# A change to a kernel

A Trainium2 kernel in raw Bass. Each change is traced through the code before it is run; then its result is given, and at the end why.

## The inputs

From the reference program:

~~~python
kernel_name = 'mk_adaln_attn_ffn_d1_seqx_r4_ac83b5'
~~~

The reference program's inputs, by name, type and shape:

~~~text
x: float32 [2, 1024, 256]
cond_8: float32 [2, 8]
L0_cond_W_base: float32 [256, 256]
L0_cond_b_base: float32 [256]
L0_cond_As: float32 [8, 16, 256]
L0_cond_Bs: float32 [8, 256, 16]
L0_attn_in_proj_w: float32 [1024, 256]
L0_attn_out_proj_w: float32 [256, 512]
L0_attn_conv_w_f: float32 [512, 4]
L0_attn_conv_b_f: float32 [512]
L0_attn_x_proj_w_f: float32 [48, 512]
L0_attn_dt_proj_w_f: float32 [512, 16]
L0_attn_dt_proj_b_f: float32 [512]
L0_attn_A_log_f: float32 [512, 16]
L0_attn_D_f: float32 [512]
L0_attn_conv_w_r: float32 [512, 4]
L0_attn_conv_b_r: float32 [512]
L0_attn_x_proj_w_r: float32 [48, 512]
L0_attn_dt_proj_w_r: float32 [512, 16]
L0_attn_dt_proj_b_r: float32 [512]
L0_attn_A_log_r: float32 [512, 16]
L0_attn_D_r: float32 [512]
L0_cond2_weight: float32 [8, 256, 256]
L0_cond2_mask: float32 [256, 256]
L0_cond2_bias: float32 [256]
L0_ffn_Wg: float32 [256, 8]
L0_ffn_bg: float32 [8]
L0_ffn_W1: float32 [8, 256, 1024]
L0_ffn_W2: float32 [8, 1024, 256]
L0_ffn_W3: float32 [8, 256, 1024]
~~~

## The kernel

This version passes the check below. Parts that the changes do not touch are left out, as marked.

~~~python
from contextlib import ExitStack
import numpy as np
import concourse.bass as bass
from concourse import mybir
F = mybir.dt.float32
I32 = mybir.dt.int32
U32 = mybir.dt.uint32
ALU = mybir.AluOpType
ACT = mybir.ActivationFunctionType
AX = mybir.AxisListType
NB, T, C = 2, 1024, 256
DI, NS, RK, KC = 512, 16, 16, 4
XD = RK + 2 * NS
E, H = 8, 1024
NTT = NB * T // 128
NT = (2 * NB * T + E * 127) // 128
PAD = KC - 1
NQ, NA = 2 * NB, 2 * NTT
TPB = T // 128
SL, TH = 64, T // 2
NU = NQ * SL
OWN_EVERY, OWN_AT = 4, 3
NR, ND, NH, NP, KD, LAG, EV, NW = 3, 3, 3, 3, 6, 2, 4, 3
def at(q, s):
# ... lines 25 to 32 stand in the diff
CONV_AT = {9 + 2 * m_: (0, m_, 1) for m_ in range(4)}
CONV_AT |= {i: (q_, g // 2, g % 2) for q_, slots in CONV_SLOTS.items() for g, i in enumerate(slots)}
XD_AT = {19: (0, 1), 50: (1, 0), 52: (1, 1), at(1, 38): (2, 0), at(1, 40): (2, 1), at(2, 42): (3, 0), at(2, 44): (3, 1)}
AHEAD = 8
KEEP_AT = {i + AHEAD + 1: q_ for i, (q_, h_) in XD_AT.items() if h_}
X1_AT = {0: (0, 1, 0), 1: (0, 1, 1), 56: (1, 0, 0), 57: (1, 0, 1), 59: (1, 1, 0), 60: (1, 1, 1)}
IN_AT = {5 + m_: (0, m_, 1) for m_ in range(4)}
# ... lines 40 to 57 stand in the diff
    "cf", "tli", "sh", "tl", "tend", "tst", "cmp", "eif", "eid", "bse", "pa0", "pa1", "pa2",
    "pt0", "pos0", "pt1", "pos1", "posi", "lo", "hi", "lof", "hif", "hit", "rhs", "hot0", "hot1", "hot2", "hot3",
    "inv", "tokf", "des0", "des1", "tok", "des"]
RT = {name: k + 1 for k, name in enumerate(ROUTE)}
def build(nc, d, out):
    ctx = ExitStack()
    with ctx:
        def sb(name, shape, dt=F):
            return ctx.enter_context(nc.sbuf_tensor(name, shape, dt))
        def sem(name):
            return ctx.enter_context(nc.semaphore("s_" + name))
# ... lines 69 to 79 left out
        Y = [ctx.enter_context(nc.psum_tensor(f"ps_y{j}", [128, TH], F)) for j in range(2)]
# ... lines 81 to 84 left out
        PS = Y + [DU, U] + DE + P2
        X_dram = nc.dram_tensor("X_scratch", (NB * T, C), F, kind="Internal").ap()
        bc_dram = nc.dram_tensor("bc_scratch", (NB * 2, 2 * NS, T), F, kind="Internal").ap()
        arena = sb("arena", [128, 42 * T + 8 * PAD])
        am = Arena(arena)
        X = [am.view(2, T) for _ in range(NB)]
        xp = am.view(4, T + 2 * PAD)
        xc = [am.view(4, T) for _ in range(2)]
        dt, ya = am.view(KD, TH), am.view(4, T)
        sc1, cdiag = am.view(2, TH), am.view(2, 4, 128)
# ... lines 95 to 100 stand in the diff
        first = Arena(ring.rearrange("p a b n t -> p (a b n t)"))
        asm, bst, bss, wbT = first.view(C), first.view(C), first.view(NB, C), first.view(2, C)
        ident = sb("ident", [128, 128])
        wrep = sb("wrep", [128, NB])
        wmT = sb("wmT", [128, NB, 2, C])
        bb = sb("bb", [128, 2])
        ipT = sb("ipT", [128, 2, 2 * DI])
        opT = sb("opT", [128, 4, C])
        cw = sb("cw", [128, 2, 4, KC])
        cb = sb("cb", [128, 2, 4])
        xpT = sb("xpT", [128, 2, 4, XD])
        dtT = sb("dtT", [RK, 2, DI])
        dtb = sb("dtb", [128, 2, 4])
        Al = sb("Al", [128, 2, 4, NS])
# ... lines 115 to 120 stand in the diff
        hlast = sb("hlast", [128, 4, NS])
        diag = sb("diag", [128, 4, 128])
        mx = sb("mx", [128, NTT, E])
        mi = sb("mi", [128, NTT, E], U32)
        ones_r, bias2, bgr = rows[:, 0:128], rows[:, 128:128 + C], rows[:, 128 + C:128 + C + E]
# ... lines 126 to 128 left out
        HB = [slice(0, 512), slice(512, 1024)]
# ... lines 130 to 146 left out
        eid, tok, dest = (af.view(NT).bitcast(I32) for _ in range(3))
        hot, hit, rhs = af.view(NA, 128), af.view(NA, NT), af.view(NA, 2, NT)
        inv, tokf, desf = af.view(2, NT), af.view(NT), af.view(NT)
        l_w0, l_x0, l_ip, l_w, l_w2c, l_x, l_rc = (sem("l_" + n) for n in ("w0", "x0", "ip", "w", "w2c", "x", "rc"))
        l_late = sem("l_late")
        l_dump, l_bc = sem("l_dump"), sem("l_bc")
        l_ring = [sem(f"l_ring{k}") for k in range(NR)]
        l_st = [sem(f"l_st{k}") for k in range(2 + 4)]
        l_w13 = [sem(f"l_w13_{k}") for k in range(NW)]
# ... lines 156 to 162 stand in the diff
            sem(n) for n in ("bss", "pwm", "wm", "An", "A", "dz", "pad", "gdw"))
        ac_cv0, dv_cv, ac_xc, ac_cd, ac_sp, ac_se, ac_ln, gp_dt = (
            sem(n) for n in ("cv0", "cv", "xc", "cd", "sp", "se", "ln", "dt"))
        ac_dA, dv_du, gp_du, dv_u, gp_u, dv_sA, dv_sB, ac_hl, gp_hc, pe_y = (
            sem(n) for n in ("dA", "du", "gdu", "u", "gu_", "sA", "sB", "hl", "hc", "y"))
# ... lines 168 to 174 stand in the diff
        def whole(t):
            return t[tuple(slice(None) for _ in t.shape)]
        def unit(i):
# ... lines 178 to 185 left out
        def cols_of(q, th):
            return slice(th * TH, th * TH + TH) if q % 2 == 0 else slice(T - th * TH - TH, T - th * TH)
        def nth_sum(q, th, m):
            return 8 * q + 4 * th + m + 1
        def has_x(e, q, m, h):
            if q == 0 and h == 0:
                e.wait_ge(ac_xc, m + 1)
# ... lines 193 to 202 stand in the diff
            e.wait_ge(full[p], k)
            return p
        def is_read(e, name):
            p, k = place[name]
            e.wait_ge(freed[p], k)
        blk = ctx.enter_context(nc.Block())
        @blk.tensor
        def _(e):
            def take(name, banks):
                p = min(banks, key=lambda c: taken[c])
                taken[p] = len(place) + 1
                if turns[p]:
                    e.wait_ge(freed[p], turns[p])
                turns[p] += 1
                place[name] = (p, turns[p])
                return p
            def is_free(name):
                p, k = place[name]
                e.wait_ge(freed[p], k)
            early, both_side = [0, 1, 2, 3, 6, 7], [6, 7]
            def x1(b, h, m, banks):
# ... lines 224 to 229 left out
                t.then_inc(full[p], 1)
            def in_proj(b, m, h, banks):
# ... lines 232 to 237 left out
                t.then_inc(full[p], 1)
            def x_rows(q, h, banks, ks=(0, 1, 2, 3)):
# ... lines 240 to 246 left out
                if ks[-1] == 3:
                    t.then_inc(full[p], 1)
            def conv(q, m, h, ks, banks):
# ... lines 250 to 259 left out
                if ks[-1] == KC - 1:
                    t.then_inc(full[p], 1)
            def step_width(q, th, m, banks):
                is_free(("xd", q, th))
                p = take(("dt", q, th, m), banks)
                e.matmul(PS[p][:, :], dtT[:, q % 2, m * 128:m * 128 + 128], xd[0:RK, HB[th]], start=True,
                         stop=True).then_inc(full[p], 1)
            def second_weight(b, g):
# ... lines 268 to 275 left out
                if g == E - 1:
                    t.then_inc(full[p], 1)
            def gate(b, h, m, banks):
                p = take(("z", b, h, m), banks)
                for k in range(2):
                    t = e.matmul(PS[p][:, :], ipT[:, k, DI + m * 128:DI + m * 128 + 128], X[b][:, k, HB[h]],
                                 start=(k == 0), stop=(k == 1))
                t.then_inc(full[p], 1)
            def out_block(b, h, mo, banks, ks=(0, 1, 2, 3)):
                if ks[0] == 0:
# ... lines 286 to 292 stand in the diff
                    t.then_inc(full[p], 1)
            def tile(b, i, banks):
                cols = slice(i * 128, i * 128 + 128)
                for m in range(2):
                    is_free(("o", b, i // 4, m))
                if (b, i) == (0, 4):
                    is_free(("wb", NB - 1))
                p = take(("x2", b, i), banks)
                for k in range(2):
                    e.matmul(PS[p][:, 0:C], X[b][:, k, cols], wbot[:, b, k, :], start=(k == 0), stop=False)
                e.matmul(PS[p][:, 0:C], ones_r, bias2, start=False, stop=True)
                for k in range(2):
                    t = e.transpose(PS[p][:, C + k * 128:C + k * 128 + 128], X[b][:, k, cols], ident[:, :])
                t.then_inc(full[p], 1)
            def tile_T(b, i, banks):
                sX = tile_buffers(b, i)[1]
                e.wait_ge(ac_X, TILE_NO[b, i] + 1)
                p = take(("XT", b, i), banks)
                for k in range(2):
                    t = e.transpose(PS[p][:, k * 128:k * 128 + 128], sX[:, k * 128:k * 128 + 128], ident[:, :])
                t.then_inc(full[p], 1)
            def tile_lg(b, i):
                sT, p = tile_buffers(b, i)[3], place["XT", b, i][0]
                e.wait_ge(ac_XT, TILE_NO[b, i] + 1)
                for k in range(2):
                    e.matmul(PS[p][:, 0:E], sT[:, k * 128:k * 128 + 128], wg[:, k, :], start=(k == 0), stop=False)
                e.matmul(PS[p][:, 0:E], ones_r, bgr, start=False, stop=True).then_inc(pe_lg, 1)
            def add(i):
                q, th, pr, n = unit(i)
                for j in range(2):
                    m = 2 * pr + j
# ... lines 324 to 330 stand in the diff
                                 stop=False).then_inc(pe_D, 1)
                    if n == 5 + j and q % 2:
                        e.wait_ge(ac_ev, nth_sum(q - 1, 1 - th, m))
                        e.matmul(Y[j][:, :], ident[:, :], ya[:, m, cols_of(q, th)], start=False, stop=False)
# ... lines 335 to 339 left out
                t.then_inc(pe_y, 1)
            e.wait_ge(l_w0, W0)
# ... lines 342 to 348 left out
            e.wait_ge(l_x0, WX)
# ... lines 350 to 356 left out
            e.wait_ge(l_w, W1)
# ... lines 358 to 365 left out
            e.wait_ge(l_late, WL)
            early_turns.extend(turns)
            taken[:] = [0] * 8
            for p in range(2):
                e.wait_ge(freed[p], turns[p])
            def side_work(i):
                side = both_side
# ... lines 373 to 380 left out
                if i in XD_AT:
                    x_rows(*XD_AT[i], side, (0, 1))
                if i - 1 in XD_AT:
                    x_rows(*XD_AT[i - 1], side, (2, 3))
                if i in X1_AT:
                    x1(*X1_AT[i], side)
                if i in IN_AT:
# ... lines 388 to 393 stand in the diff
                    out_block(*OUT_AT[i - 1], side, (2, 3))
                if i in TILE_AT:
                    tile(*TILE_AT[i], side)
                if i - 2 in TILE_AT:
# ... lines 398 to 425 stand in the diff
                             stop=True)
            mf = mm.rearrange("p a e -> p (a e)")
            e.wait_ge(dv_rt, RT["mm"])
# ... lines 429 to 436 stand in the diff
                    e.wait_ge(dv_rt, RT[f"hot{c // 8}"])
                t = e.matmul(PS[4][:, 0:2 * NT], hot[:, c, :], rhs[:, c, :, :].rearrange("p w i -> p (w i)"),
                             start=(c == 0), stop=(c == NA - 1))
            t.then_inc(pe_inv, 1)
            warm(4)
            def tx(i):
# ... lines 443 to 445 left out
                else:
                    e.wait_ge(dv_rt, RT["inv"])
# ... lines 448 to 483 left out
        def _(e):
            def x1(b, h):
                for m in range(2):
# ... lines 487 to 489 left out
                    e.activation(X[b][:, m, HB[h]], PS[p][:, :], ACT.Identity, bias=bb[:, m:m + 1]).then_inc(freed[p], 1)
            def in_proj(b, m, h):
# ... lines 492 to 495 left out
                e.activation(xp[:, m, PAD + h * 512:PAD + h * 512 + 512], PS[p][:, :], ACT.Copy).then_inc(freed[p], 1)
# ... lines 497 to 500 left out
            def first_silu(m):
                e.wait_ge(dv_cv, 3 * (m + 1))
                e.activation(xc[0][:, m, HB[0]], xc[0][:, m, HB[0]], ACT.Silu).then_inc(ac_xc, 1)
# ... lines 504 to 509 left out
            def silu(q, m, h):
# ... lines 511 to 516 left out
                e.activation(xc[q % 2][:, m, HB[1 - h if q % 2 else h]], x, ACT.Silu,
                             bias=cb[:, q % 2, m:m + 1]).then_inc(freed[p], 1)
            def x_rows(q, h):
# ... lines 520 to 524 left out
                e.activation(xd[:, HB[h]], PS[p][0:XD, :], ACT.Copy).then_inc(freed[p], 1)
            def step_width(q, th, m):
# ... lines 527 to 531 left out
                bias = dtb[:, q % 2, m:m + 1]
                e.activation(dt[:, width_at(q, th, m), :], PS[p][:, :], ACT.Relu, bias=bias).then_inc(ac_sp, 1)
                if k >= 2:
                    e.wait_ge(gp_dt, k - 1)
                e.activation(sc1[:, m % 2, :], PS[p][:, :], ACT.Abs, bias=bias).then_inc(freed[p], 1)
            def step_exp(q, th, pr):
                for j in range(2):
                    is_read(e, ("dt", q, th, 2 * pr + j))
                    e.activation(sc1[:, j, :], sc1[:, j, :], ACT.Exp, scale=-1.0).then_inc(ac_se, 1)
            def step_ln(q, th, pr):
                for j in range(2):
                    k = 8 * q + 4 * th + 2 * pr + j
                    e.wait_ge(ac_se, k + 1)
# ... lines 545 to 551 stand in the diff
                    e.wait_ge(gp_dt, 8 * q + 4 * th + 2 * pr + 2)
                if i < 2:
                    is_read(e, ("wb", i))
                for j in (1, 0):
                    m = 2 * pr + j
                    if j and i >= 2:
                        e.wait_ge(dv_sA, i - 1)
# ... lines 559 to 569 left out
            def keep_last(i):
# ... lines 571 to 573 left out
                e.activation(hlast[:, 2 * pr + j:2 * pr + 2, n], hh[:, i % NH, j:2, TH - 1], ACT.Copy).then_inc(ac_hl, 1)
            def evac(i):
                q, th, pr, n = unit(i)
                e.wait_ge(pe_y, i + 1)
                if q == 0 and th == 0:
                    is_full(e, ("wb", NB - 1))
                elif q == 2:
                    for mo in range(2):
                        is_full(e, ("o", 0, 0, mo))
                for j in range(2):
                    e.activation(ya[:, 2 * pr + j, cols_of(q, th)], Y[j][:, ::-1], ACT.Copy).then_inc(ac_ev, 1)
            def tile(b, i):
                st, sX, sB, sT = tile_buffers(b, i)
                p = is_full(e, ("x2", b, i))
                if st < 2 and TILE_NO[b, i] >= 2:
                    e.wait_ge(l_st[st], 32 * (TILE_NO[b, i] // 2))
                e.activation(sX, PS[p][:, 0:C], ACT.Copy).then_inc(ac_X, 1)
            def tile_T(b, i):
                st, sX, sB, sT = tile_buffers(b, i)
                p = is_full(e, ("XT", b, i))
                if st < 2 and TILE_NO[b, i] >= 2:
                    e.wait_ge(pe_lg, TILE_NO[b, i] - 1)
                e.activation(sT, PS[p][:, 0:C], ACT.Copy).then_inc(ac_XT, 1)
            e.wait_ge(l_x0, WX)
            x1(0, 0)
            e.wait_ge(l_w, W1)
# ... lines 600 to 613 left out
                conv_diag(0, m)
            e.wait_ge(dv_An, 1)
            for i in range(NU):
# ... lines 617 to 623 stand in the diff
                        q, th, pr = STEP_AT[i - 2 - w]
                        step_width(q, th, 2 * pr + w)
                if i - 4 in STEP_AT:
# ... lines 627 to 642 left out
                if i - 2 in IN_AT:
                    in_proj(*IN_AT[i - 2])
                if i - 2 in GATE_AT and i - 1 not in GATE_AT:
# ... lines 646 to 664 stand in the diff
                    e.wait_ge(pe_gu, 4 * (i - 2) + 4)
                e.activation(xsT[:, i % 2, :, :].rearrange("p k t -> p (k t)"), PS[4][:, 0:C], ACT.Copy).then_inc(ac_xT, 1)
            def silu_gu(i, c):
# ... lines 668 to 670 left out
                e.activation(sg[:, c, :], PS[c][:, :], ACT.Silu).then_inc(ac_sg, 1)
            def y_out(i):
# ... lines 673 to 675 left out
                e.activation(yo[:, i % 3, :], PS[7][:, 0:C], ACT.Copy).then_inc(ac_yo, 1)
# ... lines 677 to 686 left out
        def _(e):
            def first_conv(m, k):
# ... lines 689 to 693 left out
                e.scalar_tensor_tensor(acc, xp[:, m, k:k + TH], cw[:, 0, m, k:k + 1], acc, ALU.mult,
                                       ALU.add).then_inc(dv_cv, 1)
            def second_weights(b):
                p = is_full(e, ("wb", b))
                e.tensor_tensor(wbot[:, b, :, :].rearrange("p k o -> p (k o)"), X[1][:, 0, 0:512], PS[p][:, :],
                                ALU.mult).then_inc(freed[p], 1)
            def du(i):
# ... lines 701 to 705 left out
                e.tensor_tensor(DU[:, :], dt[:, width_at(q, th, 2 * pr), :], xc[q % 2][:, 2 * pr, HB[th]],
                                ALU.mult).then_inc(dv_du, 1)
            def u(i):
# ... lines 709 to 715 left out
                e.tensor_tensor(U[:, :], DU[:, :], ring[:, turn % NR, 0, i % 2, :], ALU.mult).then_inc(dv_u, 1)
            def scans(i):
# ... lines 718 to 727 left out
                e.tensor_tensor_scan(hh[:, i % NH, 1, :], DE[i % 2][:, :], uA[:, i // 2 % 2, i % 2, :],
                                     hlast[:, 2 * pr + 1, n:n + 1] if th else 0.0, ALU.mult, ALU.add).then_inc(dv_sA, 1)
                e.wait_ge(dv_u, i + 1)
                e.tensor_tensor_scan(U[:, :] if own(i) else hh[:, i % NH, 0, :], dA[:, i % ND, :], U[:, :],
                                     hlast[:, 2 * pr, n:n + 1] if th else 0.0, ALU.mult, ALU.add).then_inc(dv_sB, 1)
            def own_product(i):
# ... lines 734 to 736 left out
                if th == 0:
                    e.tensor_copy(hlast[:, 2 * pr, n:n + 1], U[:, TH - 1:TH]).then_inc(dv_hl, 1)
                if i >= NP:
                    e.wait_ge(pe_y, i - NP + 1)
                e.tensor_tensor(hc[:, i % NP, 0, :], U[:, :], ring[:, turn % NR, 1, i % 2, :], ALU.mult).then_inc(dv_hc, 1)
            def gated(b, h, m):
                p = place["z", b, h, m][0]
# ... lines 744 to 749 stand in the diff
                e.tensor_tensor(X[b][:, mo, HB[h]], PS[p][:, :], X[b][:, mo, HB[h]], ALU.add).then_inc(freed[p], 1)
            def tile(b, i):
                st, sX, sB, sT = tile_buffers(b, i)
                p = place["x2", b, i][0]
                e.wait_ge(ac_X, TILE_NO[b, i] + 1)
                if st < 2 and TILE_NO[b, i] >= 2:
                    e.wait_ge(l_st[st], 32 * (TILE_NO[b, i] // 2))
                e.tensor_tensor(sB, PS[p][:, C:2 * C], sX, ALU.add).then_inc(freed[p], 1)
            def tile_top(b, i):
                tt = b * TPB + i
                p = place["XT", b, i][0]
                e.wait_ge(pe_lg, TILE_NO[b, i] + 1)
                e.max(mx[:, tt, :], PS[p][:, 0:E]).then_inc(dv_mx, 1)
                e.wait_ge(dv_mx, TILE_NO[b, i] + 1)
                e.max_index(mi[:, tt, :], mx[:, tt, :], PS[p][:, 0:E]).then_inc(freed[p], 1)
            def small_work(i):
                if i in YG_AT:
                    gated(*YG_AT[i])
                if i - 2 in OUT_AT:
                    out_block(*OUT_AT[i - 2])
                if i - 2 in TILE_AT:
# ... lines 771 to 776 stand in the diff
            for b in range(NB):
                e.wait_ge(pe_wm, b + 1)
                e.tensor_tensor(wmT[:, b, :, :], PS[b][:, :].rearrange("p (k o) -> p k o", k=2), wbT[:, :, :],
                                ALU.add).then_inc(dv_wm, 1)
            e.wait_ge(ac_A, 1)
            e.tensor_scalar(An[:, :, :, :], An[:, :, :, :], -1.0, None, ALU.mult).then_inc(dv_An, 1)
# ... lines 783 to 787 left out
            for p in range(2, 4):
                if early_turns[p]:
                    e.wait_ge(freed[p], early_turns[p])
            for i in range(NU):
                if i % 16 == 0:
                    du(i)
                u(i)
                scans(i)
# ... lines 796 to 817 stand in the diff
            e.wait_ge(l_rc, 16)
            e.tensor_tensor(oh0, iot, idxf[:, :, 0:1].to_broadcast([128, NTT, E]), ALU.is_equal).then_inc(dv_rt, 1)
            e.tensor_tensor(oh1, iot, idxf[:, :, 1:2].to_broadcast([128, NTT, E]), ALU.is_equal).then_inc(dv_rt, 1)
            after("oh1")
            e.tensor_tensor(mm, oh0, oh1, ALU.add).then_inc(dv_rt, 1)
            e.wait_ge(ac_ex, 1)
            e.tensor_scalar(dn, ed, 1.0, None, ALU.add).then_inc(dv_rt, 1)
# ... lines 825 to 827 left out
            e.tensor_tensor(wt[:, 1, :], ed, wt[:, 0, :], ALU.mult).then_inc(dv_rt, 1)
# ... lines 829 to 831 left out
            for k in range(E):
                e.tensor_tensor_scan(cs[:, :, k], ones[:, 0:NTT], tot[:, :, k], 0.0, ALU.mult, ALU.add).then_inc(dv_rt, 1)
            after(f"cs{E - 1}")
            e.tensor_scalar(cf, cs[:, NTT - 1, :], 127.0, None, ALU.add).then_inc(dv_rt, 1)
# ... lines 836 to 842 left out
            e.tensor_tensor_scan(tend, ones[:, 0:E], tl, 0.0, ALU.mult, ALU.add).then_inc(dv_rt, 1)
# ... lines 844 to 849 left out
            e.tensor_reduce(eif, cmpt, AX.X, ALU.add).then_inc(dv_rt, 1)
            after("eif")
            e.tensor_scalar(eid[:, :], eif, -1.0, None, ALU.add).then_inc(dv_rt, 1)
            e.tensor_scalar(bse, tst, 128.0, None, ALU.mult).then_inc(dv_rt, 1)
# ... lines 854 to 856 left out
            e.tensor_tensor(pa, pa, PS[0][:, 0:128].rearrange("p (a e) -> p a e", e=E), ALU.add).then_inc(dv_rt, 1)
            after("pa1")
            e.tensor_tensor(pa, pa, bse.rearrange("p (o e) -> p o e", o=1).to_broadcast([128, NTT, E]),
                            ALU.add).then_inc(dv_rt, 1)
            after("pa2")
            e.tensor_tensor(pt, oh0, pa, ALU.mult).then_inc(dv_rt, 1)
            after("pt0")
            e.tensor_reduce(posf[:, 0, :], pt, AX.X, ALU.add).then_inc(dv_rt, 1)
            after("pos0")
            e.tensor_tensor(pt, oh1, pa, ALU.mult).then_inc(dv_rt, 1)
            after("pt1")
            e.tensor_reduce(posf[:, 1, :], pt, AX.X, ALU.add).then_inc(dv_rt, 1)
# ... lines 869 to 914 left out
        def _(e):
            def step_width(q, th, m):
# ... lines 917 to 920 left out
                e.tensor_tensor(w, w, sc1[:, m % 2, :], ALU.add).then_inc(gp_dt, 1)
            def du(turn):
# ... lines 923 to 928 left out
                e.tensor_tensor(duA, dt[:, width_at(q, th, m), :], xc[q % 2][:, m, HB[th]], ALU.mult).then_inc(gp_du, 1)
            def u(turn):
# ... lines 931 to 934 left out
                if turn >= 2:
                    e.wait_ge(dv_sA, 2 * turn - 2)
                e.tensor_tensor(uA[:, turn % 2, :, :], duA.rearrange("p (o t) -> p o t", o=1).to_broadcast([128, 2, TH]),
                                ring[:, turn % NR, 0, :, :], ALU.mult).then_inc(gp_u, 1)
            def product(i):
                turn = i // 2
                e.wait_ge(dv_sA if own(i) else dv_sB, i + 1)
                e.wait_ge(l_ring[turn % NR], 32 * (turn // NR + 1))
                if i >= NP:
                    e.wait_ge(pe_y, i - NP + 1)
                if own(i):
                    e.tensor_tensor(hc[:, i % NP, 1, :], hh[:, i % NH, 1, :], ring[:, turn % NR, 1, i % 2, :],
                                    ALU.mult).then_inc(gp_hc, 1)
                    return
                c = ring[:, turn % NR, 1, i % 2, :].rearrange("p (o t) -> p o t", o=1).to_broadcast([128, 2, TH])
                e.tensor_tensor(hc[:, i % NP, :, :], hh[:, i % NH, :, :], c, ALU.mult).then_inc(gp_hc, 1)
            e.memset(xp[:, 0, PAD:PAD + C], 0.0).then_inc(gp_dz, 1)
            e.memset(xp[:, :, 0:PAD], 0.0)
            e.memset(xp[:, :, PAD + T:], 0.0).then_inc(gp_pad, 1)
            e.wait_ge(l_w, W1)
            e.tensor_tensor(dgw, ident[:, :].rearrange("p (o f) -> p o f", o=1).to_broadcast([128, NB * E, 128]),
                            condb[:, :, :].rearrange("p b (g o) -> p (b g) o", o=1).to_broadcast([128, NB * E, 128]),
                            ALU.mult).then_inc(gp_dw, 1)
# ... lines 958 to 969 left out
                return v.rearrange("p (a o) -> p a o", o=1).to_broadcast([128, NA, n])
            e.wait_ge(dv_rt, RT["hit"])
# ... lines 972 to 977 stand in the diff
                e.indirect_dma_start(xi[:, i % 3, :], None, X_dram,
                                     bass.IndirectOffsetOnAxis(tok[:, i:i + 1], 0)).then_inc(l_xi[i % 3], 16)
            def add_out(i):
                e.wait_ge(ac_yo, i + 1)
                e.wait_ge(l_add, 16 * i) if i else e.wait_ge(l_dump, 16)
                e.indirect_dma_start(out, bass.IndirectOffsetOnAxis(dest[:, i:i + 1], 0), yo[:, i % 3, :], None,
                                     compute_op=ALU.add).then_inc(l_add, 16)
# ... lines 985 to 993 left out
        def _(e):
            for dst, k in ((wrep, "wrep"), (bst, "BsT"), (asm, "As2"), (wbT, "WbT")):
                e.dma_start(whole(dst), d[k]).then_inc(l_w0, 16)
            for dst, k in ((bb, "bb"), (X[0], "xT0")):
                e.dma_start(whole(dst), d[k]).then_inc(l_x0, 16)
            e.dma_start(whole(ipT), d["ipT"]).then_inc(l_ip, 16)
            for dst, k in ((cw, "cw"), (cb, "cb"), (xpT, "xpT"), (dtT, "dtT"), (dtb, "dtb"), (Al, "Al"), (Dd, "Dd"),
                           (ident, "ident"), (condb, "condb")):
                e.dma_start(whole(dst), d[k]).then_inc(l_w, 16)
            e.wait_ge(gp_dz, 1)
# ... lines 1004 to 1010 stand in the diff
                    is_read(e, ("xd", 0, h))
                    e.dma_start(bc_dram[0][:, HB[h]], xd[RK:XD, HB[h]]).then_inc(l_bc, 16)
                    return
                for half in range(2):
                    is_read(e, ("xd", q, half))
                e.dma_start(bc_dram[q], xd[RK:XD, :]).then_inc(l_bc, 16)
            def ring_load(turn):
# ... lines 1018 to 1025 left out
                for w in range(2):
                    e.dma_start(ring[:, turn % NR, w, :, :],
                                bc_dram[q:q + 1, w * NS + 2 * n2:w * NS + 2 * n2 + 2, HB[th]].to_broadcast(
                                    [128, 2, TH])).then_inc(l_ring[turn % NR], 16)
            def store(b, i):
                st, sX, sB, sT = tile_buffers(b, i)
                tt = b * TPB + i
                e.wait_ge(ac_X, TILE_NO[b, i] + 1)
                e.dma_start(X_dram[tt * 128:tt * 128 + 128, :], sX).then_inc(l_st[st], 16)
                is_read(e, ("x2", b, i))
                e.dma_start(out[tt * 128:tt * 128 + 128, :], sB).then_inc(l_st[st], 16)
            keep_rows(0, 0)
            for i in range(NU + AHEAD):
# ... lines 1039 to 1042 left out
                if i == 4:
                    for b in range(NB):
                        is_read(e, ("wb", b))
                    e.dma_start(X[1], d["xT1"]).then_inc(l_x, 16)
                if i in XT_AT:
                    b, h = XT_AT[i]
                    for m in range(4):
                        is_full(e, ("z", b, h, m))
                    e.dma_start(X[b][:, :, HB[h]], d[f"xT{b}"][:, :, HB[h]]).then_inc(l_x, 16)
                if i - AHEAD in TILE_AT:
                    store(*TILE_AT[i - AHEAD])
                if i == at(3, 32):
                    for m in range(2):
                        for h in range(2):
# ... lines 1057 to 1063 stand in the diff
                    e.wait_ge(pe_gu, 4 * (i - NW) + 4)
                for w, k in ((w1, "W1"), (w3, "W3")):
                    e.dma_start(w[:, i % NW, :, :], d[k][bass.ds(e13, 1)].rearrange("o p k h -> (o p) k h")).then_inc(
                        l_w13[i % NW], 16)
                if i >= NW:
                    e.wait_ge(pe_yy, i - NW + 1)
                e.dma_start(w2[:, i % NW, :, :], d["W2"][bass.ds(e13, 1)].rearrange("o p k h -> (o p) k h")).then_inc(
# ... lines 1071 to 1076 stand in the diff
            for i in range(1, NT):
                if i + 2 < NT:
                    load_13(i + 2)
            e.wait_ge(l_add, 16 * NT)
def layout(i):
    f = {k: np.asarray(v) for k, v in i.items()}
    ca = np.ascontiguousarray
# ... lines 1084 to 1099 left out
    o["xpT"] = both("x_proj_w", lambda a: a.T.reshape(4, 128, XD).transpose(1, 0, 2))
    o["dtT"] = both("dt_proj_w", lambda a: a.T)
    o["dtb"] = both("dt_proj_b", lambda a: a.reshape(4, 128).T)
    o["Al"] = both("A_log", lambda a: a.reshape(4, 128, NS).transpose(1, 0, 2))
    o["Dd"] = both("D", lambda a: a.reshape(4, 128).T)
    o["w2c"] = ca(f["L0_cond2_weight"].transpose(2, 0, 1).reshape(2, 128, E, C).transpose(1, 2, 0, 3).reshape(128, E, 512))
# ... lines 1106 to 1111 stand in the diff
    o["W2"] = ca(f["L0_ffn_W2"].reshape(E, 8, 128, C).transpose(0, 2, 1, 3))
    lanes = np.arange(128, dtype=np.float32)
    ids = np.tile(np.arange(NB * T, dtype=np.float32).reshape(NTT, 128).T + 1, (1, 2))
    o["rc"] = np.concatenate([
        np.broadcast_to(np.arange(E, dtype=np.float32), (128, NTT, E)).reshape(128, NTT * E),
# ... lines 1117 to 1134 left out
~~~

## The check

Each version is built for the chip and then run in the instruction-level simulator with its race detector on. The run must end, and the outputs must be finite and agree with the reference within bounds. A version can fail by a data race, a semaphore race, a deadlock, NaN or inf, wrong values, a read of memory that it has not written, or a refusal by the build. The simulator fills memory that was never written with NaN and refuses most reads of bytes that still belong to an earlier tile.

## Change 1, to the kernel above

~~~diff
--- before.py
+++ after.py
@@ -25,8 +25,8 @@
     return q * SL + s
 STEP_AT = {3: (0, 0, 1), 22: (0, 1, 0), 36: (0, 1, 1), 54: (1, 0, 0), at(1, 3): (1, 0, 1),
            at(1, 22): (1, 1, 0), at(1, 36): (1, 1, 1), at(1, 42): (2, 0, 0), at(2, 1): (2, 0, 1),
-           at(2, 18): (2, 1, 0), at(2, 33): (2, 1, 1), at(2, 46): (3, 0, 0), at(2, 58): (3, 0, 1),
-           at(3, 9): (3, 1, 0), at(3, 25): (3, 1, 1)}
+           at(2, 18): (2, 1, 0), at(2, 33): (2, 1, 1), at(2, 46): (3, 0, 0), at(2, 59): (3, 0, 1),
+           at(3, 8): (3, 1, 0), at(3, 28): (3, 1, 1)}
 CONV_SLOTS = {1: (24, 26, 30, 32, 38, 40, 44, 46),
               2: (at(1, 10), at(1, 12), at(1, 16), at(1, 18), at(1, 24), at(1, 26), at(1, 30), at(1, 32)),
               3: (at(1, 59), at(1, 61), at(2, 21), at(2, 23), at(2, 27), at(2, 29), at(2, 36), at(2, 38))}
@@ -40,18 +40,17 @@
 IN_AT |= {i: (1, k // 2, k % 2) for k, i in enumerate((62, 63, at(1, 1), at(1, 2), at(1, 5), at(1, 6), at(1, 8), at(1, 9)))}
 GATE_AT = {at(1, 44): (0, 1, 0), at(1, 45): (0, 1, 1), at(1, 49): (0, 1, 2), at(1, 50): (0, 1, 3),
            at(2, 3): (0, 0, 0), at(2, 4): (0, 0, 1), at(2, 8): (0, 0, 2), at(2, 9): (0, 0, 3),
-           at(3, 27): (1, 1, 0), at(3, 28): (1, 1, 1), at(3, 33): (1, 1, 2), at(3, 34): (1, 1, 3),
-           at(3, 60): (1, 0, 0), at(3, 62): (1, 0, 1)}
-LAST_GATES = [(1, 0, 2), (1, 0, 3)]
-GATES = list(GATE_AT.values()) + LAST_GATES
+           at(3, 30): (1, 1, 0), at(3, 31): (1, 1, 1), at(3, 35): (1, 1, 2), at(3, 36): (1, 1, 3)}
+GATES = list(GATE_AT.values())
+LATE_AT = {at(2, 57): 0, at(2, 61): 1, at(3, 6): 2, at(3, 10): 3}
 YG_AT = {g + 3: x for g, x in GATE_AT.items() if g + 3 < NU}
-XT_AT = {at(1, 56): (0, 1), at(2, 15): (0, 0), at(3, 40): (1, 1), NU + 1: (1, 0)}
+XT_AT = {at(1, 56): (0, 1), at(2, 15): (0, 0), at(3, 42): (1, 1), at(3, 55): (1, 0)}
 XT_NO = {(0, 1): 2, (0, 0): 3, (1, 1): 4, (1, 0): 5}
 OUT_AT = {at(1, 55): (0, 1, 0), at(1, 56): (0, 1, 1), at(2, 14): (0, 0, 0), at(2, 15): (0, 0, 1),
-          at(3, 39): (1, 1, 0), at(3, 40): (1, 1, 1)}
-TILE_AT = {at(2, 49): (0, 4), at(2, 53): (0, 5), at(2, 60): (0, 6), at(3, 0): (0, 7),
-           at(3, 4): (0, 0), at(3, 12): (0, 1), at(3, 16): (0, 2), at(3, 20): (0, 3),
-           at(3, 44): (1, 4), at(3, 48): (1, 5), at(3, 52): (1, 6), at(3, 56): (1, 7)}
+          at(3, 41): (1, 1, 0), at(3, 42): (1, 1, 1)}
+TILE_AT = {at(2, 49): (0, 4), at(2, 53): (0, 5), at(2, 62): (0, 6), at(3, 2): (0, 7),
+           at(3, 11): (0, 0), at(3, 15): (0, 1), at(3, 19): (0, 2), at(3, 23): (0, 3),
+           at(3, 46): (1, 4), at(3, 50): (1, 5), at(3, 54): (1, 6), at(3, 58): (1, 7)}
 TILES = list(TILE_AT.values()) + [(1, i) for i in range(4)]
 TILE_NO = {x: k for k, x in enumerate(TILES)}
 ROUTE = ["ed", "idx", "oh0", "oh1", "mm", "dn", "rc", "wt", "tot"] + [f"cs{e}" for e in range(E)] + [
@@ -95,6 +94,8 @@
         ring = am.view(NR, 2, 2, TH)
         dA, hh, hc = am.view(ND, TH), am.view(NH, 2, TH), am.view(NP, 2, TH)
         duA, uA = am.view(TH), am.view(2, 2, TH)
+        zl = [xp[:, m, 0:TH] for m in range(4)]
+        sTt = [xc[0][:, c, 2 * C:4 * C] for c in range(2)]
         dgw = hh.rearrange("p a j t -> p (a j t)")[:, 0:NB * E * 128].rearrange("p (k f) -> p k f", f=128)
         xd = am.view(T)
         xd, rows = xd[0:XD, :], xd[64:65, 0:128 + C + E]
@@ -115,6 +116,7 @@
         An = sb("An", [128, 2, 4, NS])
         Dd = sb("Dd", [128, 2, 4])
         wg = sb("wg", [128, 2, E])
+        b2c = sb("b2c", [128, 2])
         condb = sb("condb", [128, NB, E])
         wbot = sb("wbot", [128, NB, 2, C])
         stg = sb("stg", [128, 2, 3, C])
@@ -156,7 +158,7 @@
         l_w2 = [sem(f"l_w2_{k}") for k in range(NW)]
         l_xi = [sem(f"l_xi{k}") for k in range(3)]
         l_add = sem("l_add")
-        W0, W1, WX, WL = 4 * 16, 9 * 16, 2 * 16, 3 * 16
+        W0, W1, WX, WL = 4 * 16, 9 * 16, 2 * 16, 4 * 16
         full = [sem(f"full{p}") for p in range(8)]
         freed = [sem(f"freed{p}") for p in range(8)]
         dv_bss, pe_wm, dv_wm, dv_An, ac_A, gp_dz, gp_pad, gp_dw = (
@@ -168,7 +170,7 @@
         dv_hc, dv_hl = sem("dhc"), sem("dhl")
         ac_dgD, pe_D, ac_ev = (sem(n) for n in ("dgD", "D", "ev"))
         ac_z = sem("z")
-        ac_X, ac_XT, pe_lg, dv_mx = (sem(n) for n in ("X", "XT", "lg", "mx"))
+        ac_X, ac_XT, pe_lg, dv_mx, dv_lg = (sem(n) for n in ("X", "XT", "lg", "mx", "lgt"))
         dv_rt, ac_ex, pe_rx, gp_rw, pe_inv = (sem(n) for n in ("rt", "ex", "rx", "rw", "inv"))
         dv_xw, pe_tx, ac_xT, pe_gu, ac_sg, dv_hm, pe_yy, ac_yo = (
             sem(n) for n in ("xw", "tx", "xT", "gu", "sg", "hm", "yy", "yo"))
@@ -193,10 +195,7 @@
             else:
                 is_read(e, ("cv", q, m, 1 - h if q % 2 else h))
         def tile_buffers(b, i):
-            if (b, i // 4) != (1, 0):
-                return i % 2, stg[:, i % 2, 0, :], stg[:, i % 2, 1, :], stg[:, i % 2, 2, :]
-            sX, sB, sT = (xc[0][:, i, w * C:w * C + C] for w in range(3))
-            return 2 + i, sX, sB, sT
+            return i % 2, stg[:, i % 2, 0, :], stg[:, i % 2, 1, :], stg[:, i % 2, 2, :]
         place, turns, taken, early_turns = {}, [0] * 8, [0] * 8, []
         def is_full(e, name):
             p, k = place[name]
@@ -286,7 +285,10 @@
                     take(("o", b, h, mo), banks)
                 p = place["o", b, h, mo][0]
                 for k in ks:
-                    is_free(("z", b, h, k))
+                    if (b, h) == (1, 0):
+                        e.wait_ge(dv_lg, k + 1)
+                    else:
+                        is_free(("z", b, h, k))
                     t = e.matmul(PS[p][:, :], opT[:, k, mo * 128:mo * 128 + 128], ya[:, k, HB[h]],
                                  start=(k == 0), stop=(k == 3))
                 if ks[-1] == 3:
@@ -324,7 +326,10 @@
                     if n == 0:
                         if i >= 16:
                             qe, the, pre, _ = unit(i - 16)
-                            e.wait_ge(ac_ev, nth_sum(qe, the, 2 * pre + j))
+                            if qe == 3 and the:
+                                e.wait_ge(dv_lg, 2 * pre + j + 1)
+                            else:
+                                e.wait_ge(ac_ev, nth_sum(qe, the, 2 * pre + j))
                         e.wait_ge(ac_dgD, i // 16 * 2 + j + 1)
                         has_x(e, q, m, th)
                         e.matmul(Y[j][:, :], diag[:, 2 + j, :], xc[q % 2][:, m, HB[th]], start=True,
@@ -388,6 +393,8 @@
                     in_proj(*IN_AT[i], side)
                 if i in GATE_AT:
                     gate(*GATE_AT[i], side)
+                if i in LATE_AT:
+                    gate(1, 0, LATE_AT[i], side)
                 if i in OUT_AT:
                     out_block(*OUT_AT[i], side, (0, 1))
                 if i - 1 in OUT_AT:
@@ -398,28 +405,47 @@
                     tile_T(*TILE_AT[i - 2], side)
                 if i - 4 in TILE_AT:
                     tile_lg(*TILE_AT[i - 4])
+                if i >= NU - 2:
+                    out_block(1, 0, i - NU + 2, side, (0, 1))
+            def last_x2(i):
+                cols = slice(i * 128, i * 128 + 128)
+                p = take(("x2", 1, i), [2, 3, 6, 7])
+                for w in range(2):
+                    at_w = slice(w * C, w * C + C)
+                    for k in range(2):
+                        e.matmul(PS[p][:, at_w], X[1][:, k, cols], wbot[:, 1, k, :], start=(k == 0), stop=False)
+                    e.matmul(PS[p][:, at_w], ones_r, bias2, start=False, stop=(w == 0))
+                for k in range(2):
+                    t = e.matmul(PS[p][:, C + k * 128:C + k * 128 + 128], X[1][:, k, cols], ident[:, :], start=False,
+                                 stop=(k == 1))
+                t.then_inc(full[p], 1)
             for i in range(NU + LAG):
                 if i < NU:
                     side_work(i)
-                else:
-                    e.wait_ge(dv_sA, i - 1)
-                    gate(*LAST_GATES[i - NU], [4 + i - NU])
                 if i >= LAG:
                     add(i - LAG)
+            for k in (2, 3):
+                for mo in range(2):
+                    out_block(1, 0, mo, both_side, (k,))
+            e.wait_ge(dv_sA, NU)
             e.wait_ge(dv_sB, NU)
             e.wait_ge(dv_hc, owned(NU - 1))
-            every = [2, 3, 4, 5, 6, 7, 0, 1]
-            for mo in range(2):
-                out_block(1, 0, mo, every)
-            e.wait_ge(ac_ev, 8 * NQ)
+            for c in range(2):
+                take(("xT2", c), [2 + c])
+            for k in range(2):
+                is_free(("o", 1, 0, k))
+                for c in range(2):
+                    t = e.matmul(PS[2 + c][:, :], wbot[:, 1, k, c * 128:c * 128 + 128], X[1][:, k, HB[0]],
+                                 start=(k == 0), stop=(k == 1))
+                    if k == 1:
+                        t.then_inc(full[2 + c], 1)
             for i in range(4):
-                tile(1, i, every)
-            for i in range(4):
-                tile_T(1, i, every)
-            for i in range(4):
-                tile_lg(1, i)
-            for p in range(8):
-                e.wait_ge(freed[p], turns[p])
+                p = take(("lg", i), [(4, 5, 0, 1)[i]])
+                for c in range(2):
+                    is_free(("xT2", c))
+                    e.matmul(PS[p][:, 0:E], sTt[c][:, i * 128:i * 128 + 128], wg[:, c, :], start=(c == 0), stop=False)
+                e.matmul(PS[p][:, 0:E], ones_r, bgr, start=False, stop=True).then_inc(full[p], 1)
+            last_x2(0)
             def warm(n):
                 for _ in range(n):
                     e.matmul(PS[5][:, :], ident[:, :], opT[:, 0:2, :].rearrange("p k o -> p (k o)"), start=True,
@@ -429,8 +455,10 @@
             e.wait_ge(l_rc, 16)
             e.matmul(PS[1][:, 0:128], ones, mf, start=True, stop=True).then_inc(pe_rx, 1)
             e.matmul(PS[0][:, 0:128], triu, mf, start=True, stop=True).then_inc(pe_rx, 1)
-            e.wait_ge(dv_rt, RT["eid"])
-            warm(6)
+            for i in range(1, 4):
+                last_x2(i)
+            for p in range(8):
+                e.wait_ge(freed[p], turns[p])
             e.wait_ge(gp_rw, 1)
             for c in range(NA):
                 if c % 8 == 0:
@@ -545,7 +573,10 @@
                     e.activation(sc1[:, j, :], sc1[:, j, :], ACT.Ln, bias=1.0).then_inc(ac_ln, 1)
             def gate(b, h, m):
                 p = is_full(e, ("z", b, h, m))
-                e.activation(PS[p][:, :], PS[p][:, :], ACT.Silu).then_inc(ac_z, 1)
+                if (b, h) == (1, 0):
+                    e.activation(zl[m], PS[p][:, :], ACT.Silu).then_inc(freed[p], 1)
+                else:
+                    e.activation(PS[p][:, :], PS[p][:, :], ACT.Silu).then_inc(ac_z, 1)
             def decay(i):
                 q, th, pr, n = unit(i)
                 if n == 0:
@@ -617,7 +648,7 @@
                 decay(i)
                 if i >= 2 and unit(i - 2)[1] == 0:
                     keep_last(i - 2)
-                if i >= EV and (i - EV) % 16 == 15:
+                if i >= EV and (i - EV) % 16 == 15 and i - EV < at(3, 32):
                     evac(i - EV)
                 for w in range(2):
                     if i - 2 - w in STEP_AT:
@@ -646,19 +677,20 @@
                     for g in (i - 3, i - 2):
                         if g in GATE_AT:
                             gate(*GATE_AT[g])
+                if i - 2 in LATE_AT:
+                    gate(1, 0, LATE_AT[i - 2])
                 if i - 2 in TILE_AT:
                     tile(*TILE_AT[i - 2])
                 if i - 4 in TILE_AT:
                     tile_T(*TILE_AT[i - 4])
-            for m in range(1, 4):
-                gate(1, 0, m)
-            evac(NU - 1)
-            for i in range(4):
-                tile(1, i)
-            for i in range(4):
-                tile_T(1, i)
+            p = is_full(e, ("xT2", 0))
+            e.wait_ge(l_late, WL)
+            e.activation(sTt[0], PS[p][:, :], ACT.Identity, bias=b2c[:, 0:1]).then_inc(freed[p], 1)
             e.wait_ge(dv_rt, RT["ed"])
             e.activation(ed, ed, ACT.Exp).then_inc(ac_ex, 1)
+            for i in range(4):
+                p = is_full(e, ("x2", 1, i))
+                e.activation(xc[0][:, i, 0:2 * C], PS[p][:, :], ACT.Copy).then_inc(freed[p], 1)
             def xT(i):
                 e.wait_ge(pe_tx, i + 1)
                 if i >= 2:
@@ -744,6 +776,10 @@
                 e.wait_ge(ac_z, GATES.index((b, h, m)) + 1)
                 e.wait_ge(ac_ev, nth_sum(2 * b + 1, 1 - h, m))
                 e.tensor_tensor(ya[:, m, HB[h]], ya[:, m, HB[h]], PS[p][:, :], ALU.mult).then_inc(freed[p], 1)
+            def last_gated(m):
+                e.wait_ge(pe_y, at(3, 32 + 16 * (m // 2) + 16))
+                is_read(e, ("z", 1, 0, m))
+                e.tensor_tensor(ya[:, m, HB[0]], Y[m % 2][:, ::-1], zl[m], ALU.mult).then_inc(dv_lg, 1)
             def out_block(b, h, mo):
                 p = is_full(e, ("o", b, h, mo))
                 e.wait_ge(l_x, 16 * XT_NO[b, h])
@@ -771,6 +807,9 @@
                     tile(*TILE_AT[i - 2])
                 if i - 4 in TILE_AT:
                     tile_top(*TILE_AT[i - 4])
+                if i == at(3, 50):
+                    for m in range(2):
+                        last_gated(m)
             e.wait_ge(l_w0, W0)
             for b in range(NB):
                 e.tensor_scalar(bss[:, b, :], bst[:, :], wrep[:, b:b + 1], 2.0, ALU.mult, ALU.mult).then_inc(dv_bss, 1)
@@ -796,22 +835,26 @@
                 if own(i):
                     own_product(i)
                 small_work(i)
-            for m in range(1, 4):
-                gated(1, 0, m)
+            for m in range(2, 4):
+                last_gated(m)
             for mo in range(2):
                 out_block(1, 0, mo)
+            p = is_full(e, ("xT2", 1))
+            e.wait_ge(l_late, WL)
+            e.tensor_scalar(sTt[1], PS[p][:, :], b2c[:, 1:2], None, ALU.add).then_inc(freed[p], 1)
             for i in range(4):
-                tile(1, i)
-            for i in range(4):
-                tile_top(1, i)
+                p = is_full(e, ("lg", i))
+                e.max(mx[:, TPB + i, :], PS[p][:, 0:E]).then_inc(dv_mx, 1)
+                e.wait_ge(dv_mx, TILE_NO[1, i] + 1)
+                e.max_index(mi[:, TPB + i, :], mx[:, TPB + i, :], PS[p][:, 0:E]).then_inc(freed[p], 1)
             def after(name):
                 e.wait_ge(dv_rt, RT[name])
             def column(v, n):
                 return v.rearrange("p (a o) -> p a o", o=1).to_broadcast([128, NA, n])
-            for i in range(TPB):
+            for i in range(4, TPB):
                 is_read(e, ("XT", 1, i))
-            for k in range(2 + 4):
-                e.wait_ge(l_st[k], 32 * (6 if k < 2 else 1))
+            for i in range(4):
+                is_read(e, ("lg", i))
             e.tensor_tensor(ed, mx[:, :, 1], mx[:, :, 0], ALU.subtract).then_inc(dv_rt, 1)
             e.tensor_copy(idxf, mi[:, :, 0:2]).then_inc(dv_rt, 1)
             after("idx")
@@ -972,6 +1015,8 @@
             e.tensor_tensor(rhs[:, :, 1, :], hit, column(wt.rearrange("p s a -> p (s a)"), NT),
                             ALU.mult).then_inc(gp_rw, 1)
             e.wait_ge(dv_rt, RT["des"])
+            for k in range(2 + 4):
+                e.wait_ge(l_st[k], 32 * (6 if k < 2 else 1))
             def fetch(i):
                 if i >= 3:
                     e.wait_ge(dv_xw, i - 2)
@@ -1004,7 +1049,7 @@
             e.dma_start(out[NB * T:, :], xp[:, 0, PAD:PAD + C]).then_inc(l_dump, 16)
             e.dma_start(ya.rearrange("p a (g f) -> p (a g) f", g=2), d["w2c"]).then_inc(l_w2c, 16)
             e.dma_start(X[1][:, 0, 0:512], d["maskT"]).then_inc(l_w2c, 16)
-            for dst, k in ((wg, "wg"), (rows, "rows"), (opT, "opT")):
+            for dst, k in ((wg, "wg"), (rows, "rows"), (opT, "opT"), (b2c, "b2c")):
                 e.dma_start(whole(dst), d[k]).then_inc(l_late, 16)
             def keep_rows(q, h):
                 if q == 0:
@@ -1057,7 +1102,9 @@
                             is_read(e, ("x1", 1, m, h))
                     e.dma_start(rv.tensor[:, 0:rv.at], d["rc"]).then_inc(l_rc, 16)
             for i in range(4):
-                store(1, i)
+                is_read(e, ("x2", 1, i))
+                for dst, w in ((X_dram, 0), (out, 1)):
+                    e.dma_start(dst[T + i * 128:T + i * 128 + 128, :], xc[0][:, i, w * C:w * C + C]).then_inc(l_st[2 + i], 16)
             def load_13(i):
                 e13 = e.value_load(eid[0:1, i:i + 1], min_val=0, max_val=E - 1)
                 if i >= NW:
@@ -1071,6 +1118,9 @@
                     l_w2[i % NW], 16)
             e.wait_ge(dv_rt, RT["eid"])
             for i in range(3):
+                if i == 1:
+                    for k in range(4):
+                        e.wait_ge(l_st[2 + k], 32)
                 if i == 2:
                     e.wait_ge(l_xi[0], 16)
                 load_13(i)
@@ -1106,6 +1156,7 @@
     o["maskT"] = ca(f["L0_cond2_mask"].T.reshape(2, 128, C).transpose(1, 0, 2).reshape(128, 512))
     o["condb"] = ca(np.broadcast_to(cond, (128, NB, E)))
     o["rows"] = np.concatenate([np.ones(128, np.float32), f["L0_cond2_bias"], f["L0_ffn_bg"]])[None, :]
+    o["b2c"] = ca(f["L0_cond2_bias"].reshape(2, 128).T)
     o["wg"] = ca(f["L0_ffn_Wg"].reshape(2, 128, E).transpose(1, 0, 2))
     o["W1"] = ca(f["L0_ffn_W1"].reshape(E, 2, 128, H).transpose(0, 2, 1, 3))
     o["W3"] = ca(f["L0_ffn_W3"].reshape(E, 2, 128, H).transpose(0, 2, 1, 3))
~~~

### Trace

1. The hunks, in order.
- STEP_AT: steps (3,0,1), (3,1,0), (3,1,1) go to slots 187, 200, 220.
- GATE_AT loses (1,0,*). LATE_AT is new: slots 185, 189, 198, 202. XT_AT, OUT_AT and TILE_AT are shifted.
- `zl` views `xp[:, m, 0:TH]`; `sTt` views `xc[0][:, c, 512:1024]`. `b2c` is new, with WL = 64.
- `dv_lg` is a new semaphore. `tile_buffers` drops its xc branch.
- PE: `out_block` and `add` wait on `dv_lg`; late gates; `last_x2`; xT2 in banks 2 and 3; lg in 4, 5, 0, 1; one `warm(6)` is gone.
- ACT: late gates write `zl` and free the bank; evac stops before unit 224; new tail copies.
- DVE: `last_gated`, xT2 bias, lg top-k; the `l_st` waits leave.
- GpSimd takes the `l_st` waits. SP changes the last stores and waits before load 1. `layout` adds b2c.

2. Side banks 6 and 7. Can a PE slot wait for a consumer that needs a later PE slot? `add(i - LAG)` follows `side_work(i)`, so with PE held at slot s, `pe_y` has reached s-2. Own products at DVE iteration s need exactly that, so DVE work through s can run. ACT `decay` waits on `dv_sA, i - 1`, which admits ACT through about s+2.
The takes alternate: x2 181, XT 183, z 185, dt 187/188, z 189, x2 190, XT 192, x2 194, XT 196, z 198, dt 200/201, z 202, x2 203. z 185 reuses x2 181, freed by DVE at 183. dt 187 reuses XT 183, freed at 185. dt 188 reuses z 185, freed by ACT at 187. z 198 reuses x2 194 (196). dt 200 reuses XT 196 (198). Gates 222/223 reuse dt 220/221; gates 227/228 reuse z 222/223, freed at DVE 225/226. Outs 233/234 reuse those, freed at 230/231. Each release is reachable, taking the left-out dt body to use slots i and i+1 as ACT's `i - 2 - w` implies.

3. `zl` over `xp`. Could a convolution still read it? The last conv slot is at(2,38) = 166. The first late gate is issued at 185, and the Trainium skill's TensorE page says matmuls start and complete in program order. ACT's `is_full(e, ("z", b, h, m))` therefore follows every conv read. Input projection into xp comes before the conv reads of it, so that same wait covers it. Readers: `last_gated` does `is_read(e, ("z", 1, 0, m))`, which the Silu itself increments. Closed.

4. `l_x` counting. XT (1,1) is now issued at SP 234 and (1,0) at SP 247, both on one semaphore. DVE waits for 64 before `out_block(1,1)`. Could the fifth load supply part of that 64? `store(1,4)` runs at SP 238 + 8 = 246, and waits on `ac_X`; that needs PE `tile(1,4)`, which does `is_free(("o", b, i // 4, m))`, incremented by the DVE blocks that already passed the wait for 64. So the fifth load starts later. It overwrites X[1] HB[0], whose gate readers finished by `is_full(e, ("z", b, h, m))`.

5. Y without evac. Unit 239 ends q=3, th=1, pr=0. DVE at iteration 242 waits `pe_y` >= 240, reads Y[0] and Y[1], and raises `dv_lg` to 2. PE `add(240)` waits for 1, then 2. Is there a cycle? `small_work(242)` contains `tile_top(1,4)`, which needs `tile_lg` at PE side_work(242), before `add(240)`. Its `tile(1,5)` takes the x2(1,4) bank, freed at DVE 240. `product(242)` and the scans of 242 need `pe_y` no more than 240. No cycle. The last pair waits for 256. The operand pair is one PSUM tensor and one SBUF tensor, legal on VectorE. `cols_of(3,1)` is 0:512, so ya HB[0] is the right target, and the q=2 sum was already added on PE. Evac of 223 still runs (223 < 224), giving the counts that `gated(1,1,*)` needs.

6. `out_block(1,0)`. Slots 254 and 255 take banks 6 and 7 in turn: x2(1,7) was freed at DVE 252, and XT(1,7) is freed by `tile_top` at DVE 254, whose `pe_lg` comes from slot 254. k=2,3 follow with `dv_lg` 3 and 4. The two accumulation groups are in different banks, so the interleaving is harmless.

7. Tail banks. xT2 in 2 and 3 follows `dv_sA`, `dv_sB` = NU and `dv_hc`, so DU and U have no reader. lg in 4 and 5 has the same cover. lg in 0 and 1 follows `dv_lg` 4, which ended the Y reads. `mm` products into 0 and 1 follow DVE's `is_read(e, ("lg", i))`. `warm` writes bank 5 only after all `freed` waits.

8. Does `last_x2` lose a sum? w=1, k=0 has start=True in the same bank, which by the Trainium skill's PSUM page clears bits, not data. The w=0 half is complete. The identity matmuls use start=False over columns 256:512, whose bits w=1 set, so they add X to x2. This reproduces sB. `sTt` is (X wbot) transposed plus b2c per channel; `b2c` is `reshape(2, 128).T`, which matches column c. Its readers wait on `is_free(("xT2", c))`. ACT and DVE both wait for `l_late` at 64, the sum of four loads.

9. xc[0] use. Copies occupy columns 0:512, sTt 512:1024: disjoint. ACT's copies increment `freed`; SP's `is_read(e, ("x2", 1, i))` precedes both stores. Each `l_st[2 + i]` gets 32. GpSimd waits for 32 and 192 before fetching X_dram or adding into out. DVE's `dv_mx` waits are 13 to 16 after twelve earlier increments.

10. Tail cycle? PE reaches `RT["mm"]` after lg; `mm` needs no `ac_ex`. PE then issues x2 1 to 3; ACT has passed `ed`. SP waits for those copies, then `eid`. The chain advances.

11. Arena overlap. `last_x2(1..3)` now reads X[1], `rows` and wbot while DVE and GpSimd write routing tables, and load 0 runs before xc[0] is stored. The lines placing `af` are left out. SP issues load 0 after all x2 banks are read, and `if i == 1` waits on the xc[0] stores before load 1. What hot, hit and rhs cover is not shown.

12. Space: the arena is 43032 × 4 = 172128 bytes. The printed others (wmT, ipT, opT, dtT, wbot, stg, diag and the small ones, b2c included) add 37496, giving 209624 against about 212,800. b2c is 8 bytes of that, and fits unless left-out tensors fill the rest.

13. Width slots: (3,1,0) moves one slot earlier, to 200. If the six entries rotate, it reuses (2,1,1), last used by unit 191. (3,1,1) at 220 is ready well before 240.

14. No fault is found in the printed lines. The riskiest access is DVE's direct read of Y while PE moves to the next pass, closed by `e.wait_ge(dv_lg, 2 * pre + j + 1)`. The residual risk is a race through the unprinted arena placement of routing tables. The forecast is a pass.

Verdict before the run: it passes the check (chance of passing: 77 in 100).

### Result

The version passed the check. It also gave the right result on a Trainium2 chip.

## Why change 1 passed

A near version failed with a data race:

~~~text
PsumBankConflict: PSUM bank conflict (core 0): DVE READ(ps_de0) and the earlier PE WRITE(ps_de0) both use PSUM bank 4, partitions 0-31, and nothing orders them: the earlier instruction is PE instruction #1003 and engine DVE is only synchronized with PE instructions through #995.
Prior Instruction I-1911 :  PE Matmult wait:S[s_freed3]>=2 out=[dt.float32@ps_de0_set+24:[[512, 128], [1, 8]]] in=[dt.float32@wg_set+8:[[16, 128], [1, 8]], dt.float32@arena_set+10136:[[43032, 128], [1, 128]]] start_tensor_calc=False stop_tensor_calc=False tile_size=(128, 128) tile_position=(0, 0) 
[cut]
~~~

From that version to this one (the hunks that bear on the fault; 2 others are left out):

~~~diff
--- before.py
+++ after.py
@@ -440,11 +440,10 @@
                     if k == 1:
                         t.then_inc(full[2 + c], 1)
-            take("lg", [4])
             for i in range(4):
+                p = take(("lg", i), [(4, 5, 0, 1)[i]])
                 for c in range(2):
                     is_free(("xT2", c))
-                    e.matmul(PS[4][:, i * E:i * E + E], sTt[c][:, i * 128:i * 128 + 128], wg[:, c, :], start=(c == 0),
-                             stop=False)
-                e.matmul(PS[4][:, i * E:i * E + E], ones_r, bgr, start=False, stop=True).then_inc(pe_lg, 1)
+                    e.matmul(PS[p][:, 0:E], sTt[c][:, i * 128:i * 128 + 128], wg[:, c, :], start=(c == 0), stop=False)
+                e.matmul(PS[p][:, 0:E], ones_r, bgr, start=False, stop=True).then_inc(full[p], 1)
             last_x2(0)
             def warm(n):
@@ -845,9 +844,8 @@
             e.tensor_scalar(sTt[1], PS[p][:, :], b2c[:, 1:2], None, ALU.add).then_inc(freed[p], 1)
             for i in range(4):
-                e.wait_ge(pe_lg, TILE_NO[1, i] + 1)
-                lg = PS[4][:, i * E:i * E + E]
-                e.max(mx[:, TPB + i, :], lg).then_inc(dv_mx, 1)
+                p = is_full(e, ("lg", i))
+                e.max(mx[:, TPB + i, :], PS[p][:, 0:E]).then_inc(dv_mx, 1)
                 e.wait_ge(dv_mx, TILE_NO[1, i] + 1)
-                e.max_index(mi[:, TPB + i, :], mx[:, TPB + i, :], lg).then_inc(freed[4] if i == 3 else dv_top, 1)
+                e.max_index(mi[:, TPB + i, :], mx[:, TPB + i, :], PS[p][:, 0:E]).then_inc(freed[p], 1)
             def after(name):
                 e.wait_ge(dv_rt, RT[name])
@@ -856,6 +854,6 @@
             for i in range(4, TPB):
                 is_read(e, ("XT", 1, i))
-            e.wait_ge(dv_top, 3)
-            is_read(e, "lg")
+            for i in range(4):
+                is_read(e, ("lg", i))
             e.tensor_tensor(ed, mx[:, :, 1], mx[:, :, 0], ALU.subtract).then_inc(dv_rt, 1)
             e.tensor_copy(idxf, mi[:, :, 0:2]).then_inc(dv_rt, 1)
~~~

The tail now computes the last four logit groups while DVE already ranks the first. Each group has its own bank: `p = take(("lg", i), [(4, 5, 0, 1)[i]])`, and DVE starts with `is_full(e, ("lg", i))`. PE can therefore write a later group while DVE reads an earlier one, and the two engines stay in different banks.

The near version put all four in `PS[4][:, i * E:i * E + E]` and signalled `pe_lg` after each. The message names the bank and ps_de0. The write at offset 24 is group 3 (3 × 8), and `wg_set+8` makes it the c = 1 matmul, PE #1003. With three matmuls per group, #995 is the last of group 0, so DVE had waited for group 0 only. The reader is likely `e.max` on group 0; the message says only DVE READ. Disjoint columns do not help.

The deciding rule is in the message and in the Trainium skill's PSUM page: two engines must be ordered by bank × quadrant, not by address. Before banks 0 and 1 are reused for the `mm` products, `is_read(e, ("lg", i))` closes the logit reads. Banks 4 and 5 are free because PE waited for `dv_sA` at NU, and the Y reads ended with `dv_lg` at 4.

The trace in hindsight. The forecast was right. Steps 5, 7 and 9 carried it: the direct Y reads, the tail banks, and the store waits. Step 7 listed banks 4, 5, 0 and 1 and their earlier users, but never asked whether DVE ranks one group while PE writes the next, the fault of the near version. Step 2 took the second width slot from ACT's loop, and step 11 left the routing tables' placement open. The pass settles both for the simulator, along with the space doubt of step 12; the chip result was also right.

To carry over. When several small matmul groups are signalled one by one to a reader on another engine, check that a group still being written never shares a PSUM bank and quadrant with the group being read, even at disjoint columns.
